# A change to a kernel

A Trainium2 kernel in Tile for eight cores. Each change is traced through the code before it is run; then its result is given, and at the end why.

## The inputs

From the reference program:

~~~python
kernel_name = 'mk_xattn_ffn_d1_seqx_r4_282c24'
~~~

The reference program's inputs, by name, type and shape, before any split over the cores:

~~~text
x: bfloat16 [32, 256, 256]
ctx_1024: bfloat16 [32, 120, 256]
L0_xattn_Wq: bfloat16 [256, 256]
L0_xattn_Wk: bfloat16 [256, 256]
L0_xattn_Wv: bfloat16 [256, 256]
L0_xattn_Wp: bfloat16 [256, 256]
L0_xattn_bp: bfloat16 [256]
L0_ffn_norm_weight: bfloat16 [256]
L0_ffn_router_weight: bfloat16 [16, 256]
L0_ffn_router_bias: bfloat16 [16]
L0_ffn_fc1_weight: bfloat16 [16, 1024, 256]
L0_ffn_fc1_bias: bfloat16 [16, 1024]
L0_ffn_fc2_weight: bfloat16 [16, 256, 1024]
L0_ffn_fc2_bias: bfloat16 [16, 256]
~~~

## The kernel

This version passes the check below. Parts that the changes do not touch are left out, as marked.

~~~python
import numpy as np
import ml_dtypes
import concourse.replica_groups as rgs
from concourse import mybir, bass
from concourse.libnrt import PhysicalAddress
AF = mybir.ActivationFunctionType
ALU = mybir.AluOpType
AX = mybir.AxisListType
BF = mybir.dt.bfloat16
F32 = mybir.dt.float32
F16 = mybir.dt.float16
I32 = mybir.dt.int32
U32 = mybir.dt.uint32
CORES = ("core_a", "core_b", "hbm")
GROUP = [list(range(8))]
SCALE = 0.25
EPS = 1e-5
SAFE = 75.0
LIST = 128
ROW = 272
YROW = 260
NROUNDS = 6
FIRST = (0.02, 0.05, 0.075, 0.095, 0.115, 0.14, 0.2)
NT = 7
NDV = 4
EDGES = (-1.0,) + FIRST + (1.0,)
def const_tables():
# ... lines 28 to 47 left out
    late = {
# ... lines 49 to 68 left out
        "ubase": (f32([-128.0 * u for u in range(8)]), F32),
        "pw8": (f32([8.0 ** (1 - q) for q in range(NROUNDS + 1)]), F32),
    }
    return early, late
def input_shard_spec():
    return {
        "x": (CORES, None, None),
        "ctx_1024": (CORES, None, None),
        "L0_ffn_fc1_weight": (CORES, None, None),
        "L0_ffn_fc1_bias": (CORES, None),
        "L0_ffn_fc2_weight": (CORES, None, None),
        "L0_ffn_fc2_bias": (CORES, None),
    }
def kernel(tc, ins, outs):
    nc = tc.nc
    V, S, G, T = nc.vector, nc.scalar, nc.gpsimd, nc.tensor
# ... lines 85 to 87 left out
    zrows = nc.dram_tensor("zrows", [8, 128, 8, ROW], BF)
    ydr = [nc.dram_tensor(f"ydr{e}", [4097, YROW], BF) for e in range(2)]
    with nc.allow_low_precision(reason="counts up to 128 are exact in bf16"), tc.sbuf_pool(name="sb", bufs=1) as sb, tc.sbuf_pool(name="wk", bufs=2) as wk, \
            tc.psum_pool(name="ps", bufs=1) as pp:
        def m_ps(shape, dt=F32, name="m", tag=None):
            return pp.tile(shape, dt, name=name, tag="m", bufs=3)
        def s_ps(name="s"):
            return pp.tile([128, 2, 512], F32, name=name, tag="s", bufs=2)
        const = {}
        def load_consts(table, name):
# ... lines 98 to 107 left out
            t = sb.tile([128, at], F32, name=name)
            nc.sync.dma_start(out=t[:], in_=src[:])
            for k, (o, n, dt) in spans.items():
                v = t[:, o:o + n]
                const[k] = v if dt == F32 else v.bitcast(dt)
        early, late = const_tables()
        xt = sb.tile([128, 4, 2, 256], BF, name="xt")
        wq = sb.tile([128, 2, 256], BF, name="wq")
        wk_ = sb.tile([128, 2, 256], BF, name="wk_")
        wv = sb.tile([128, 2, 256], BF, name="wv")
        wpx = sb.tile([128, 2, 288], BF, name="wpx")
        ctx = sb.tile([120, 4, 256], BF, name="ctx")
        small = sb.tile([18, 256], BF, name="small")
# ... lines 121 to 135 left out
        bpx = sb.tile([1, 288], BF, name="bpx")
        nc.sync.dma_start(out=bpx[:, 0:256], in_=ins["L0_xattn_bp"].rearrange("(o d) -> o d", o=1))
        rb = sb.tile([1, 16], BF, name="rb")
        nc.sync.dma_start(out=rb[:], in_=ins["L0_ffn_router_bias"].rearrange("(o d) -> o d", o=1))
        wn = sb.tile([128, 4, 2048], BF, name="wn", tag="wnsel")
        w1n = [wn[:, e].rearrange("p (c d) -> p c d", c=8) for e in range(2)]
        w2n = [wn[:, 2 + e].rearrange("p (c f) -> p c f", c=2) for e in range(2)]
        b1 = sb.tile([128, 2, 8], BF, name="b1")
        b1f = sb.tile([128, 2, 8], F32, name="b1f")
        b2b = sb.tile([128, 2, 256], BF, name="b2b")
# ... lines 146 to 149 left out
        fin = sb.tile([128, 8, 8, 256], BF, name="fin")
        nc.sync.dma_start(out=b2b[:], in_=ins["L0_ffn_fc2_bias"].rearrange("(o e) d -> o e d", o=1).to_broadcast([128, 2, 256]))
        pidc = sb.tile([128, 1], F32, name="pidc")
# ... lines 153 to 155 left out
        onesb = sb.tile([128, 128], BF, name="onesb")
        V.memset(onesb[:], 1.0)
        warm = sb.tile([128, 1], F32, name="warm")
        S.activation(out=warm[:], in_=onesb[:, 0:1], func=AF.Exp)
        ET = mybir.EngineType
        busy = sb.tile([128, 512], BF, name="busy")
        V.memset(busy[:], 0.0)
        wmt = pp.tile([128, 512], F32, name="wmt", tag="wm", bufs=1)
        def pe_busy(n):
            for _ in range(n):
                T.matmul(wmt[:], lhsT=onesb[:], rhs=busy[:], start=True, stop=True)
        ctxT = [sb.tile([128, 4, 120], BF, name=f"ctxT{c}") for c in range(2)]
        kT = [[[sb.tile([128, 240], BF, name=f"kT{o}{a}{q}") for q in range(2)] for a in range(2)] for o in range(2)]
        wqc = sb.tile([128, 2, 256], BF, name="wqc")
        st1 = [sb.tile([128, 2, 6], F32, name=f"st1{b}") for b in range(4)]
        mv1 = [sb.tile([128, 2, 2], F32, name=f"mv1{b}") for b in range(4)]
        veps = [sb.tile([128, 2], F32, name=f"veps{b}") for b in range(4)]
        rstd = [sb.tile([128, 2], F32, name=f"rstd{b}") for b in range(4)]
        rsh = [sb.tile([128, 2, 2], BF, name=f"rsh{b}") for b in range(4)]
        xT = [sb.tile([128, 2, 256], BF, name=f"xT{b}") for b in range(4)]
        qT = [sb.tile([128, 2, 256], BF, name=f"qT{b}") for b in range(4)]
        vz = [sb.tile([120, 16, 17], BF, name=f"vz{b}") for b in range(4)]
        pb = [None] * 4
        held = {}
        late_acts = []
        deferring = [False]
        def act(fn):
            if deferring[0]:
                late_acts.append(fn)
            else:
                fn()
        def flush_acts():
            for fn in late_acts:
                fn()
            late_acts.clear()
        def split(dst_hi, dst_lo, src):
            V.tensor_copy(dst_hi, src)
            V.tensor_tensor(out=dst_lo, in0=src, in1=dst_hi, op=ALU.subtract)
        def stage_bn(b):
            for h in range(2):
                V.bn_stats(out=st1[b][:, h, :], in_=xt[:, b, h, :])
            for h in range(2):
                V.bn_aggr(out=mv1[b][:, h, :], in_=st1[b][:, h, :])
            V.tensor_scalar(out=veps[b][:], in0=mv1[b][:, :, 1], scalar1=EPS, scalar2=None, op0=ALU.add)
            G.tensor_tensor(out=rstd[b][:], in0=veps[b][:], in1=mhalf[:, 0:2], op=ALU.pow)
        def stage_xt(b):
            tp = m_ps([128, 2, 256], BF, "xtp")
            for kc in range(2):
                for h in range(2):
                    T.transpose(tp[:, kc, h * 128:(h + 1) * 128], xt[:, b, h, kc * 128:(kc + 1) * 128], ident)
            act(lambda: S.copy(xT[b][:], tp[:]))
        def stage_rsh(b):
            split(rsh[b][:, 0], rsh[b][:, 1], rstd[b][:])
        def stage_rb(b):
            rp = m_ps([128, 256], F32, "rp")
            for h in range(2):
                for a in range(2):
                    T.matmul(rp[:, h * 128:(h + 1) * 128], lhsT=rsh[b][:, a, h:h + 1].to_broadcast([128, 128]), rhs=ident, start=(a == 0), stop=(a == 1))
            rB = wk.tile([128, 256], F32, name="rB", tag="rB")
            act(lambda: S.copy(rB[:], rp[:]))
            held["rB", b] = rB
        def stage_q(b):
            qp = m_ps([128, 2, 256], F32, "qp")
            for oc in range(2):
                for kc in range(2):
                    T.matmul(qp[:, oc], lhsT=wqc[:, kc, oc * 128:(oc + 1) * 128], rhs=xT[b][:, kc], start=(kc == 0), stop=(kc == 1))
            held["qp", b] = qp
        def stage_qm(b):
            V.tensor_tensor(out=qT[b][:], in0=held["qp", b][:], in1=held["rB", b][:].unsqueeze(1).to_broadcast([128, 2, 256]), op=ALU.mult)
        def stage_v(b):
            vp = m_ps([120, 256], F32, "vp")
            for kc in range(2):
                T.matmul(vp[:], lhsT=ctxT[kc][:, b, :], rhs=wv[:, kc], start=(kc == 0), stop=(kc == 1))
            act(lambda: S.copy(vz[b][:, :, 0:16], vp[:].rearrange("p (h d) -> p h d", d=16)))
        smT = sb.tile([128, 2, 18], F32, name="smT")
        wr = sb.tile([128, 2, 16], F32, name="wr")
        wrb = sb.tile([128, 2, 2, 16], BF, name="wrb")
        wc = sb.tile([128, 2, 16], F32, name="wc")
        sq = sb.tile([128, 2, 16], F32, name="wsq")
        rs = sb.tile([128, 16], F32, name="rs")
        Rsq = sb.tile([128, 1], F32, name="Rsq")
        Re = sb.tile([128, 1], F32, name="Re")
        wpT = sb.tile([128, 2, 256], BF, name="wpT")
        rbb = sb.tile([128, 16], F32, name="rbb")
        bpT = sb.tile([128, 2], BF, name="bpT")
        pws = sb.tile([128, 2, 16], F32, name="pws")
        bws = sb.tile([1, 16], F32, name="bws")
        def stage_router(k):
# ... lines 244 to 265 left out
            elif k == 3:
# ... lines 267 to 283 left out
                split(bpx[:, 256:272], bpx[:, 272:288], bws[:])
            else:
                rt = m_ps([128, 128], F32, "rt4")
                for c in range(2):
                    T.matmul(rt[:, 48:64], lhsT=onesf, rhs=sq[:, c], start=(c == 0), stop=(c == 1))
                T.matmul(rt[:, 112:128], lhsT=onesb[0:1, :], rhs=rb[:], start=True, stop=True)
                V.tensor_scalar(out=rs[:], in0=rt[:, 48:64], scalar1=16.2 * 16.2, scalar2=1e-12, op0=ALU.mult, op1=ALU.add)
                V.tensor_copy(rbb[:], rt[:, 112:128])
# ... lines 292 to 295 left out
        rsum = [sb.tile([128, 16], F32, name=f"rsum{t}") for t in range(8)]
        OT = [sb.tile([128, 2, 128], BF, name=f"OT{t}") for t in range(8)]
        x1 = sb.tile([128, 8, 256], F32, name="x1")
        st2 = sb.tile([128, 8, 6], F32, name="st2")
        mv2 = [sb.tile([128, 2], F32, name=f"mv2{t}") for t in range(8)]
        u2 = [sb.tile([128, 2], F32, name=f"u2{b}") for b in range(4)]
        s2 = sb.tile([128, 8], F32, name="s2")
        rl = [sb.tile([128, 2, 16], F32, name=f"rl{b}") for b in range(4)]
        lge = sb.tile([128, 16, 8], F32, name="lge")
        x1r = sb.tile([128, 8, 256], F32, name="x1r")
        rows = sb.tile([128, 8, ROW], BF, name="rows")
        qkm = sb.tile([128, 2, 2], F32, name="qkm")
        qa = sb.tile([128, 2], F32, name="qa")
        qsq = sb.tile([128, 2, 1024], BF, name="qsq", tag="selq")
        ksq = sb.tile([128, 2, 480], BF, name="ksq", tag="gtk")
        def stage_ksq():
            for oc in range(2):
                for q in range(2):
                    G.tensor_tensor(out=ksq[:, oc, 240 * q:240 * q + 240], in0=kT[oc][0][q][:], in1=kT[oc][1][q][:], op=ALU.add)
                G.tensor_tensor(out=ksq[:, oc], in0=ksq[:, oc], in1=ksq[:, oc], op=ALU.mult)
        def stage_sq(b, eng=G):
            eng.tensor_tensor(out=qsq[:, :, b * 256:(b + 1) * 256], in0=qT[b][:], in1=qT[b][:], op=ALU.mult)
        def stage_bound(w, oc):
            src = ksq if w else qsq
            V.tensor_scalar(out=src[:, oc], in0=src[:, oc], scalar1=1.0, scalar2=0.0, op0=ALU.mult, op1=ALU.max, accum_out=qkm[:, w, oc:oc + 1])
        def stage_safe():
            G.tensor_tensor(out=qa[:], in0=qkm[:, 0], in1=qkm[:, 1], op=ALU.mult)
            G.tensor_tensor(out=qa[:], in0=qa[:], in1=const["phalf"].to_broadcast([128, 2]), op=ALU.pow)
        def stage_safe2():
            hs = sb.tile([128, 2, 8], F32, name="hs")
            V.tensor_tensor(out=hs[:], in0=const["hsel"].unsqueeze(1).to_broadcast([128, 2, 8]), in1=qa[:].unsqueeze(2).to_broadcast([128, 2, 8]), op=ALU.mult)
            held["hs"] = hs
        def stage_safe3():
            hs = held["hs"]
            hp_ = pp.tile([1, 16], F32, name="hsp", tag="s", bufs=2)
            T.matmul(hp_[:], lhsT=onesf[:, 0:1], rhs=hs[:].rearrange("p o h -> p (o h)"), start=True, stop=True)
            hb = sb.tile([1, 1], F32, name="hb")
            V.tensor_reduce(out=hb[:], in_=hp_[:], axis=AX.X, op=ALU.max)
            safe = sb.tile([1, 1], I32, name="safe")
            V.tensor_scalar(out=safe[:], in0=hb[:], scalar1=SAFE / SCALE, scalar2=None, op0=ALU.is_le)
            return safe
        def stage_p_max(t):
            b = t // 2
            h2 = t % 2
            Pq = wk.tile([128, 16, 120], BF, name="Pq", tag="big")
            mr = wk.tile([128, 16], F32, name="mr")
            for oc in range(2):
                for hf in range(2):
                    h0 = oc * 8 + hf * 4
                    sp = s_ps("spq")
                    for par in range(2):
                        for ii in range(2):
                            r0 = 32 * (2 * hf + ii)
                            T.matmul(sp[:, ii, par * 120:(par + 1) * 120], lhsT=qT[b][r0:r0 + 32, oc, h2 * 128:(h2 + 1) * 128], rhs=kT[oc][par][b // 2][r0:r0 + 32, b % 2 * 120:b % 2 * 120 + 120], start=True, stop=True)
                    sv_ = sp[:, :, 0:240].rearrange("p a (c s) -> p a c s", c=2)
                    m4 = mr[:, h0:h0 + 4].rearrange("p (a c) -> p a c", c=2)
                    V.tensor_reduce(out=m4, in_=sv_, axis=AX.X, op=ALU.max)
                    Sx = wk.tile([128, 2, 2, 120], F32, name="Sx", tag="rB")
                    V.tensor_tensor(out=Sx[:], in0=sv_, in1=m4.unsqueeze(3).to_broadcast([128, 2, 2, 120]), op=ALU.subtract)
                    S.activation(out=Pq[:, h0:h0 + 4, :], in_=Sx[:].rearrange("p a c s -> p (a c) s"), func=AF.Exp, scale=SCALE)
            P = wk.tile([120, 16, 128], BF, name="Pm", tag="big")
            for hf in range(2):
                pt = pp.tile([120, 8, 128], BF, name="pmt", tag="s", bufs=2)
# ... lines 359 to 363 left out
        def stage_s(k):
            b, oc, hf = k // 4, k // 2 % 2, k % 2
            sp = s_ps("sp")
            sps[k] = sp
            for par in range(2):
                for ii in range(2):
                    r0 = 32 * (2 * hf + ii)
                    T.matmul(sp[0:120, ii, par * 256:(par + 1) * 256], lhsT=kT[oc][par][b // 2][r0:r0 + 32, b % 2 * 120:b % 2 * 120 + 120], rhs=qT[b][r0:r0 + 32, oc], start=True, stop=True)
        def stage_e(k):
            b = k // 4
            if k % 4 == 0:
                pb[b] = wk.tile([120, 16, 256], BF, name="P", tag="big")
            S.activation(out=pb[b][:, 4 * (k % 4):4 * (k % 4) + 4, :], in_=sps[k][0:120].rearrange("p a (c q) -> p (a c) q", c=2), func=AF.Exp, scale=SCALE)
        def stage_o(t, P, h2, tail=False):
            op = pp.tile([128, 16, 17], F32, name="opt", tag="s", bufs=2) if tail else m_ps([128, 16, 17], F32, "op")
            for h in range(16):
                T.matmul(op[:, h, :], lhsT=P[:, h, h2 * 128:(h2 + 1) * 128], rhs=vz[t // 2][:, h, :], start=True, stop=True)
            On = wk.tile([128, 16, 16], BF, name="On")
            V.reciprocal(rsum[t][:], op[:, :, 16])
            V.tensor_tensor(out=On[:], in0=op[:, :, 0:16], in1=rsum[t][:].unsqueeze(2).to_broadcast([128, 16, 16]), op=ALU.mult)
            held["On", t] = On
        def stage_ot(t, tag="m", bufs=3):
            ot = pp.tile([128, 2, 128], BF, name="otp" + tag, tag=tag, bufs=bufs)
            for c in range(2):
                T.transpose(ot[:, c, :], held["On", t][:, c * 8:(c + 1) * 8, :].rearrange("p h d -> p (h d)"), ident)
            act(lambda: S.copy(OT[t][:], ot[:]))
        def stage_x1(t, h):
            stage_xp(t, h)
            stage_xd(t, h)
        def stage_xp(t, h, res=False):
            xp = m_ps([128, 288], F32, "xp")
            b = t // 2
            held["xp", t] = xp
            for c in range(2):
                T.matmul(xp[:], lhsT=OT[t][:, c, :], rhs=wpx[:, c], start=(c == 0), stop=False)
            for c in range(2):
                T.matmul(xp[:, 256:288], lhsT=xT[b][:, c, h * 128:(h + 1) * 128], rhs=wrb[:, c].rearrange("p a e -> p (a e)"), start=False, stop=False)
            if res:
                T.matmul(xp[:, 0:256], lhsT=ident, rhs=xt[:, b, h], start=False, stop=False)
            T.matmul(xp[:], lhsT=onesb[0:1, :], rhs=bpx[:], start=False, stop=True)
        def stage_xd(t, h, res=False):
            b = t // 2
            xp = held["xp", t]
            if res:
                V.bn_stats(out=st2[:, t, :], in_=xp[:, 0:256])
            else:
                V.tensor_tensor(out=x1[:, t, :], in0=xp[:, 0:256], in1=xt[:, b, h], op=ALU.add)
                V.bn_stats(out=st2[:, t, :], in_=x1[:, t, :])
            V.tensor_reduce(out=rl[b][:, h, :], in_=xp[:, 256:288].rearrange("p (a e) -> p e a", a=2), axis=AX.X, op=ALU.add)
            if res:
                late_acts.append(lambda: S.copy(x1[:, t, :], xp[:, 0:256]))
            V.bn_aggr(out=mv2[t][:], in_=st2[:, t, :])
            V.tensor_scalar(out=u2[b][:, h:h + 1], in0=mv2[t][:, 1:2], scalar1=EPS * EPS / (1.0 + EPS), scalar2=None, op0=ALU.add)
        def stage_s2(b):
            G.tensor_tensor(out=s2[:, 2 * b:2 * b + 2], in0=u2[b][:], in1=mhalf[:, 0:2], op=ALU.pow)
        def stage_rows(t, eng):
            eng.tensor_scalar(out=rows[:, t, 0:256], in0=x1[:, t, :], scalar1=mv2[t][:, 0:1], scalar2=s2[:, t:t + 1], op0=ALU.subtract, op1=ALU.mult)
        lb = sb.tile([128, 8, 16], F32, name="lb")
        mx = sb.tile([128, 8], F32, name="mx")
        pe = sb.tile([128, 8, 16], F32, name="pe")
        sm = sb.tile([128, 8], F32, name="sm")
        rs_ = sb.tile([128, 8], F32, name="rs_")
        def stage_prob(b0, n):
            ts = slice(2 * b0, 2 * b0 + 2 * n)
            m = 2 * n
            for b in range(b0, b0 + n):
                V.tensor_tensor(out=lb[:, 2 * b:2 * b + 2], in0=rl[b][:], in1=s2[:, 2 * b:2 * b + 2].unsqueeze(2).to_broadcast([128, 2, 16]), op=ALU.mult)
            V.tensor_tensor(out=lb[:, ts], in0=lb[:, ts], in1=rbb[:].unsqueeze(1).to_broadcast([128, m, 16]), op=ALU.add)
            V.tensor_reduce(out=mx[:, ts], in_=lb[:, ts], axis=AX.X, op=ALU.max)
            V.tensor_tensor(out=lb[:, ts], in0=lb[:, ts], in1=mx[:, ts].unsqueeze(2).to_broadcast([128, m, 16]), op=ALU.subtract)
            S.activation(out=pe[:, ts], in_=lb[:, ts], func=AF.Exp)
            V.tensor_reduce(out=sm[:, ts], in_=pe[:, ts], axis=AX.X, op=ALU.add)
            V.reciprocal(rs_[:, ts], sm[:, ts])
            V.tensor_tensor(out=rows[:, ts, 256:272], in0=pe[:, ts], in1=rs_[:, ts].unsqueeze(2).to_broadcast([128, m, 16]), op=ALU.mult)
        def stage_rot(b, eng):
            for g in range(4):
                u0 = 2 * (b ^ g)
                gsl = slice(32 * g, 32 * g + 32)
                eng.tensor_tensor(out=lge[gsl, :, u0:u0 + 2], in0=rl[b][gsl].rearrange("p t e -> p e t"), in1=s2[gsl, 2 * b:2 * b + 2].unsqueeze(1).to_broadcast([32, 16, 2]), op=ALU.mult)
        V.tensor_copy(b1f[:], b1[:])
        w1T = [sb.tile([128, 2, 8, 128], BF, name=f"w1T{e}") for e in range(2)]
        w2T = [sb.tile([128, 8, 256], BF, name=f"w2T{e}") for e in range(2)]
        def stage_wp(e, q, tail=False):
            if q < 2:
                tp = pp.tile([128, 8, 128], BF, name="w1tq", tag="wm", bufs=1) if tail else pp.tile([128, 16, 128], BF, name="w1tp", tag="s", bufs=2)
                for fc in range(8):
                    T.transpose(tp[:, fc, :], w1n[e][:, fc, q * 128:(q + 1) * 128], ident)
            else:
                w2v = w2n[e].rearrange("p c (f k) -> p c k f", k=8)
                tp = pp.tile([128, 8, 256], BF, name="w2tp", tag="s", bufs=2)
                for f4 in range(4):
                    for dc in range(2):
                        T.transpose(tp[:, f4, dc * 128:(dc + 1) * 128], w2v[:, dc, (q - 2) * 4 + f4, :], ident)
            held["w", e, q] = tp
        def stage_we(e, q, js=(0, 1)):
            tp = held["w", e, q]
            for j in js:
                if q < 2:
                    S.activation(out=w1T[e][:, q, 4 * j:4 * j + 4], in_=tp[:, 4 * j:4 * j + 4], func=AF.Copy, scale=smT[:, q, 16:17])
                else:
                    f0 = (q - 2) * 4 + 2 * j
                    S.copy(w2T[e][:, f0:f0 + 2, :], tp[:, 2 * j:2 * j + 2])
        lgs = sb.tile([128, 128], F32, name="lgs")
        def stage_lgt():
            lgt = m_ps([128, 128], F32, "lgt")
            T.transpose(lgt[:], lge[:].rearrange("p e t -> p (e t)"), identf)
            V.tensor_copy(lgs[:], lgt[:])
        for b in range(4):
            G.memset(vz[b][:, :, 16:17], 1.0)
        with tc.manual_schedule(engines={ET.PE, ET.Activation, ET.DVE, ET.Pool}):
            pe_busy(7)
            tp = [m_ps([128, 4, 120], BF, f"ctxp{c}") for c in range(2)]
            for c in range(2):
                for b in range(4):
                    T.transpose(tp[c][:, b, :], ctx[:, b, c * 128:(c + 1) * 128], ident[0:120, 0:120])
            stage_bn(0)
            S.copy(ctxT[1][:], tp[1][:])
            stage_xt(0)
            V.tensor_copy(ctxT[0][:], tp[0][:])
            cm = m_ps([128, 256], F32, "cm")
            for kc in range(2):
                T.matmul(cm[:], lhsT=onesb[:], rhs=wq[:, kc], start=(kc == 0), stop=(kc == 1))
            for kc in range(2):
                V.scalar_tensor_tensor(out=wqc[:, kc], in0=cm[:], scalar=-1.0 / 256, in1=wq[:, kc], op0=ALU.mult, op1=ALU.add)
            stage_rsh(0)
            pe_busy(1)
            def stage_kp(oc, q):
                kp = m_ps([128, 240], F32, "kp")
                for kc in range(2):
                    T.matmul(kp[:], lhsT=wk_[:, kc, oc * 128:(oc + 1) * 128], rhs=ctxT[kc][:, 2 * q:2 * q + 2].rearrange("p b s -> p (b s)"), start=(kc == 0), stop=(kc == 1))
                V.tensor_scalar(out=kT[oc][0][q][:], in0=kp[:], scalar1=meo[:, 0:1], scalar2=None, op0=ALU.mult)
                act(lambda: S.activation(out=kT[oc][1][q][:], in_=kp[:], func=AF.Copy, scale=meo[:, 1:2]))
            stage_kp(0, 0)
            pe_busy(1)
            stage_rb(0)
            stage_q(0)
            stage_qm(0)
            pe_busy(3)
            stage_s(0)
            stage_s(1)
            for k in range(16):
                b, i = divmod(k, 4)
                a = b - 1
                stage_e(k)
                flush_acts()
                deferring[0] = 0 < k < 15
                if i == 0:
                    if b < 2:
                        stage_bn(b + 1 if b == 0 else 3)
                    if b == 0:
                        stage_kp(1, 0)
                        stage_xt(1)
                    else:
                        if b < 3:
                            stage_q(b + 1)
                        stage_o(2 * a, pb[a], 0)
                    if b == 1:
                        stage_router(3)
                elif i == 1:
                    if b == 0:
                        stage_rsh(1)
                        stage_rb(1)
                        stage_q(1)
                        stage_router(0)
                    else:
                        if b < 3:
                            stage_qm(b + 1)
# ... lines 531 to 533 left out
                        stage_v(b)
                        stage_ot(2 * a, "wm", 1)
                        if b == 1:
                            stage_kp(0, 1)
                        elif b == 2:
                            stage_rot(0, V)
                elif i == 2:
                    if b == 0:
                        stage_qm(1)
                        stage_bn(2)
                        stage_v(0)
                        stage_router(1)
                    else:
                        if b == 1:
                            stage_rsh(3)
                        stage_ot(2 * a + 1, "wm", 1)
                        stage_xp(2 * a, 0, b == 3)
                        stage_xd(2 * a, 0, b == 3)
                        if b == 2:
                            stage_sq(3, V)
                        if b == 1:
                            stage_kp(1, 1)
                            stage_router(4)
                else:
                    if b == 0:
                        stage_rsh(2)
                    if b < 2:
                        stage_xt(b + 2)
                        stage_rb(b + 2)
                    if b == 0:
                        stage_router(2)
                    else:
                        if b < 3:
                            stage_x1(2 * a + 1, 1)
                            stage_s2(a)
                    if b == 1:
                        stage_ksq()
                        stage_sq(0)
                        stage_sq(1)
                if k == 12:
                    stage_bound(1, 0)
                    stage_bound(1, 1)
                if k == 13:
                    stage_bound(0, 0)
                    stage_bound(0, 1)
                    stage_safe()
                    stage_rows(0, G)
                    stage_rows(1, G)
                if k < 4:
                    pe_busy(2)
                if k < 14:
                    stage_s(k + 2)
            deferring[0] = False
            stage_o(6, pb[3], 0, True)
            stage_o(7, pb[3], 1, True)
            stage_xp(5, 1, True)
            stage_ot(6)
            stage_xd(5, 1, True)
            stage_s2(2)
            stage_ot(7, "s", 2)
            flush_acts()
            stage_rot(1, V)
            stage_safe2()
            stage_xp(6, 0, True)
            stage_xd(6, 0, True)
            stage_rows(2, G)
            safe_t = stage_safe3()
            stage_xp(7, 1, True)
            flush_acts()
            stage_xd(7, 1, True)
            stage_s2(3)
            flush_acts()
            stage_wp(0, 0, True)
            stage_we(0, 0)
            stage_wp(0, 1)
            stage_we(0, 1)
            stage_rot(2, V)
            stage_rot(3, V)
            stage_lgt()
            stage_wp(0, 2)
            stage_we(0, 2)
            stage_wp(0, 3)
        safe = nc.values_load(safe_t[:], engines=[ET.PE, ET.Activation, ET.DVE, ET.Pool], min_val=0, max_val=1)
        with tc.If(safe == 0, preferred_fallthrough_block=True):
            for t in range(8):
                stage_o(t, stage_p_max(t), 0)
                stage_ot(t)
                stage_x1(t, t % 2)
                if t % 2:
                    stage_s2(t // 2)
                    stage_rot(t // 2, V)
            stage_lgt()
            for t in range(3):
                stage_rows(t, V)
        bdp, bdn, tri, iopos, cu = (const[k] for k in ("bdp", "bdn", "tri", "iopos", "cu"))
        k7, thr, scol, scolh, em, tri16, sh16, rcol, posc = (const[k] for k in ("k7", "thr", "scol", "scolh", "em", "tri16", "sh16", "rcol", "posc"))
        sv = const["sv"].rearrange("p (g q) -> p g q", g=4)
        tri16, sh16, em, rcol = tri16[0:16], sh16[0:16], em[0:16], rcol[0:16]
        T1 = sb.tile([128, NT], F32, name="T1")
        V.tensor_scalar(out=T1[:], in0=const["ftab"], scalar1=Re[:], scalar2=None, op0=ALU.mult)
        dfR = sb.tile([128, NT + 1], F32, name="dfR")
        dwR = sb.tile([128, NT + 1], F32, name="dwR")
        V.tensor_scalar(out=dfR[:], in0=const["dfirst"], scalar1=Re[:], scalar2=None, op0=ALU.mult)
        V.tensor_scalar(out=dwR[:], in0=const["dwid"], scalar1=Re[:], scalar2=None, op0=ALU.mult)
        ge1 = sb.tile([128, NT + 1], F32, name="ge1")
        V.memset(ge1[:], 1.0)
        nullr = sb.tile([1, YROW], BF, name="nullr")
        V.memset(nullr[:], 0.0)
        V.memset(nullr[:, 258:260].bitcast(F32), -1.0)
        for e in range(2):
            nc.sync.dma_start(out=ydr[e][4096:4097, :], in_=nullr[:])
        L = sb.tile([128, 128], F32, name="L")
        SN = sb.tile([16, 16], F32, name="SN")
        yv = [ydr[e][0:4096, :].rearrange("(r p g) f -> p r (g f)", r=8, g=4) for e in range(2)]
        with tc.collective(replica_groups=GROUP, shared_outs=[L[:], zrows[:], SN[:], ydr[0][:], ydr[1][:], fin[:]], sems=11) as cc:
            i0 = cc.remote_dma_broadcast_einops(L[:], lgs[:], remote_sem=cc.sems[0], rearrange="R (S e t) f -> S (e R t) f", sizes={"e": 2, "t": 8})
            for t in range(3, 6):
                stage_rows(t, G)
            stage_rows(6, G)
            stage_rows(7, G)
            stage_prob(0, 4)
            stage_we(0, 3)
            zr = zrows[:].rearrange("r p t f -> p r (t f)")
            i1 = cc.remote_dma_broadcast_einops(zr, rows[:].rearrange("p t f -> p (t f)"), remote_sem=cc.sems[1], repeat="R p f -> S p R f")
            for g in range(4):
                gsl = slice(32 * g, 32 * g + 32)
                if g == 0:
                    nc.sync.dma_start(out=x1r[gsl], in_=x1[gsl])
                else:
                    for v in range(4):
                        w = v ^ g
                        nc.sync.dma_start(out=x1r[gsl, 2 * v:2 * v + 2], in_=x1[gsl, 2 * w:2 * w + 2])
            cc.wait_inc(cc.sems[0], i0, acquire=[L[:]])
            lo = sb.tile([128, 1], F32, name="lo")
            Tt = T1
            st1 = sb.tile([128, 1], F32, name="stw")
            st = sb.tile([128, NROUNDS + 1], F32, name="st")
            with tc.manual_schedule(engines={ET.PE, ET.Activation}):
                for r in range(NROUNDS):
                    cnt = wk.tile([128, NT], BF, name="cnt")
                    for k in range(NT):
                        junk = wk.tile([128, 128], BF, name=f"junk{k}")
                        if k < NDV:
                            V.tensor_scalar(out=junk[:], in0=L[:], scalar1=Tt[:, k:k + 1], scalar2=0.0, op0=ALU.is_ge, op1=ALU.add, accum_out=cnt[:, k:k + 1])
                        else:
                            S.activation(out=junk[:], in_=L[:], func=AF.Sign, bias=Tt[:, k:k + 1], scale=-1.0, accum_out=cnt[:, k:k + 1])
                    if r > 0:
                        stage_we(1, (r - 1) // 2, ((r - 1) % 2,))
                    tot = m_ps([128, NT], F32, "tot")
                    T.matmul(tot[:, 0:NDV], lhsT=bdp, rhs=cnt[:, 0:NDV], start=True, stop=True)
                    T.matmul(tot[:, NDV:NT], lhsT=bdn, rhs=cnt[:, NDV:NT], start=True, stop=True)
                    if r % 2 == 0 or r == NROUNDS - 1:
                        stage_wp(1, (r + 1) // 2)
                    ge = wk.tile([128, NT], F32, name="ge")
                    nge = wk.tile([128, 1], F32, name="nge")
                    if r == 0:
                        jk = wk.tile([128, NT + 1], F32, name="jk")
                        jk2 = wk.tile([128, NT + 1], F32, name="jk2")
                        V.tensor_tensor(out=ge1[:, 0:NT], in0=tot[:], in1=thr, op=ALU.is_ge)
                        V.scalar_tensor_tensor(out=jk2[:], in0=ge1[:], scalar=1.0, in1=dwR[:], op0=ALU.mult, op1=ALU.mult, accum_out=st1[:])
                        V.scalar_tensor_tensor(out=jk[:], in0=ge1[:], scalar=1.0, in1=dfR[:], op0=ALU.mult, op1=ALU.mult, accum_out=lo[:])
                        Tt = wk.tile([128, NT], F32, name="Tt")
                        V.tensor_scalar(out=Tt[:], in0=k7, scalar1=st1[:], scalar2=lo[:], op0=ALU.mult, op1=ALU.add)
                        V.tensor_scalar(out=st[:], in0=const["pw8"], scalar1=st1[:], scalar2=None, op0=ALU.mult)
                    else:
                        V.scalar_tensor_tensor(out=ge[:], in0=tot[:], scalar=1.0, in1=thr, op0=ALU.mult, op1=ALU.is_ge, accum_out=nge[:])
                        if r + 1 < NROUNDS:
                            Tt = wk.tile([128, NT], F32, name="Tt")
                            V.scalar_tensor_tensor(out=Tt[:], in0=st[:, r:r + 1].to_broadcast([128, NT]), scalar=nge[:], in1=Ta[:], op0=ALU.mult, op1=ALU.add)
                        lo2 = wk.tile([128, 1], F32, name="lo2")
                        V.scalar_tensor_tensor(out=lo2[:], in0=nge[:], scalar=st[:, r:r + 1], in1=lo[:], op0=ALU.mult, op1=ALU.add)
                        lo = lo2
                    if r + 2 < NROUNDS:
                        Ta = wk.tile([128, NT], F32, name="Ta")
                        V.tensor_scalar(out=Ta[:], in0=k7, scalar1=st[:, r + 2:r + 3], scalar2=lo[:], op0=ALU.mult, op1=ALU.add)
                for j in range(5, 8):
                    stage_we(1, j // 2, (j % 2,))
            M = sb.tile([128, 128], F32, name="M")
            nb_ = sb.tile([128, 1], BF, name="nb_")
            C = sb.tile([128, 128], F32, name="C")
            Bx = sb.tile([128, 3], F32, name="Bx")
            C16 = sb.tile([128, 128], F16, name="C16")
            oh1 = sb.tile([128, 4, 128], F16, name="oh1")
            oh2 = sb.tile([128, 4, 128], F16, name="oh2")
            v_i = sb.tile([128, 2, 4], I32, name="v_i")
            w_i = sb.tile([128, 2, 4], I32, name="w_i")
            rowi = [sb.tile([128, 4], I32, name=f"rowi{e}") for e in range(2)]
            idxf = sb.tile([128, 2, 4], F32, name="idxf")
            ct = sb.tile([128, 2, 4, 2], F32, name="ct")
            ctu = sb.tile([128, 2, 2], F32, name="ctu")
            cti = sb.tile([128, 2, 4], I32, name="cti")
            bxs = sb.tile([1, 16, 2, 8], F32, name="bxs")
            accs = [[sb.tile([128, 2], F32, name=f"acc{e}{o}") for o in range(2)] for e in range(2)]
            gt = sb.tile([128, 2, 4, ROW], BF, name="gt", tag="gtk")
            zflat = zrows[:].rearrange("r p t f -> (r p t) f")
            gps = {}
            def k_pe(e):
                es = slice(64 * e, 64 * e + 64)
                for o in (1, 0):
                    gp = m_ps([128, 2, 128], F32, "gp") if e == 0 else pp.tile([128, 2, 128], F32, name="gps", tag="s", bufs=2)
                    gps[e, o] = gp
                    for k in range(2):
                        g = 2 * k + o
                        T.matmul(gp[:, k, :], lhsT=oh2[es, g, :], rhs=C16[es, :], start=True, stop=False)
                        T.matmul(gp[:, k, :], lhsT=oh1[es, g, :], rhs=C16[es, :], start=False, stop=True)
                ctp = m_ps([128, 4, 2], F32, "ctp")
                gps[e, 2] = ctp
                for g in range(4):
                    T.matmul(ctp[:, g, :], lhsT=oh2[es, g, :], rhs=cu[es, 0:2], start=True, stop=False)
                    T.matmul(ctp[:, g, :], lhsT=oh1[es, g, :], rhs=cu[es, 0:2], start=False, stop=True)
            def k_acc(e):
                for k in range(2):
                    g = 2 * k + 1
                    junk = wk.tile([128, 128], BF, name=f"jc{g}")
                    S.activation(out=junk[:], in_=gps[e, 1][:, k, :], func=AF.Sign, bias=scolh[:, g:g + 1], scale=-1.0, accum_out=accs[e][1][:, k:k + 1])
                for k in range(2):
                    g = 2 * k
                    junk = wk.tile([128, 128], BF, name=f"jc{g}")
                    V.tensor_scalar(out=junk[:], in0=gps[e, 0][:, k, :], scalar1=scol[:, g:g + 1], scalar2=0.0, op0=ALU.is_le, op1=ALU.add, accum_out=accs[e][0][:, k:k + 1])
            def k_row(e):
                V.tensor_copy(ct[:, e], gps[e, 2][:])
                V.tensor_scalar(out=ctu[:, e], in0=ct[:, e, 1::2, 1], scalar1=512.0, scalar2=None, op0=ALU.add)
                V.scalar_tensor_tensor(out=v_i[:, e, 0::2], in0=accs[e][0][:], scalar=8.0, in1=ct[:, e, 0::2, 1], op0=ALU.mult, op1=ALU.add)
                V.scalar_tensor_tensor(out=v_i[:, e, 1::2], in0=accs[e][1][:], scalar=4.0, in1=ctu[:, e, :], op0=ALU.mult, op1=ALU.add)
                V.tensor_copy(cti[:, e], ct[:, e, :, 0])
                V.tensor_scalar(out=w_i[:, e], in0=v_i[:, e], scalar1=7, scalar2=6, op0=ALU.logical_shift_right, op1=ALU.bitwise_and)
                V.tensor_tensor(out=w_i[:, e], in0=w_i[:, e], in1=v_i[:, e], op=ALU.bitwise_xor)
                V.tensor_tensor(out=rowi[e][:], in0=w_i[:, e], in1=cti[:, e], op=ALU.add)
            def k_idx(e):
                V.tensor_copy(idxf[:, e, 0::2], accs[e][0][:])
                V.tensor_scalar(out=idxf[:, e, 1::2], in0=accs[e][1][:], scalar1=0.5, scalar2=64.0, op0=ALU.mult, op1=ALU.add)
                V.scalar_tensor_tensor(out=idxf[:, e], in0=ct[:, e, :, 1], scalar=128.0, in1=idxf[:, e], op0=ALU.mult, op1=ALU.add)
                V.tensor_tensor(out=idxf[:, e], in0=ct[:, e, :, 0], in1=idxf[:, e], op=ALU.add)
            with tc.manual_schedule(engines={ET.PE, ET.Activation, ET.DVE}):
                V.tensor_scalar(out=M[:], in0=L[:], scalar1=lo[:], scalar2=0.0, op0=ALU.is_ge, op1=ALU.add, accum_out=nb_[:])
                bxp = m_ps([128, 1], F32, "bxp")
                T.matmul(bxp[:], lhsT=tri, rhs=nb_[:], start=True, stop=True)
                V.tensor_tensor_scan(out=C[:], data0=M[:], data1=M[:], initial=0.0, op0=ALU.add, op1=ALU.bypass)
                V.tensor_copy(Bx[:, 2:3], nb_[:])
                V.tensor_copy(Bx[:, 0:1], bxp[:])
                V.tensor_tensor(out=Bx[:, 1:2], in0=Bx[:, 0:1], in1=nb_[:], op=ALU.add)
                V.tensor_scalar(out=oh2[:], in0=sv, scalar1=Bx[:, 0:1], scalar2=None, op0=ALU.is_ge)
                V.tensor_scalar(out=C16[:], in0=C[:], scalar1=Bx[:, 0:1], scalar2=2047.0, op0=ALU.add, op1=ALU.min)
                V.tensor_scalar(out=oh1[:], in0=sv, scalar1=Bx[:, 1:2], scalar2=-1.0, op0=ALU.is_ge, op1=ALU.mult)
                bxt = pp.tile([1, 2, 128], F32, name="bxt", tag="s", bufs=2)
                T.transpose(bxt[:, 0, :], Bx[:, 0:1], identf)
                T.transpose(bxt[:, 1, :], Bx[:, 2:3], identf)
                k_pe(0)
                V.tensor_copy(bxs[:].rearrange("o a v u -> o v a u"), bxt[:].rearrange("o v (a u) -> o v a u", u=8))
# ... lines 783 to 797 left out
            lri = sb.tile([128, 8, 2], I32, name="lri")
            cs = sb.tile([16, 8], F32, name="cs")
            dl = sb.tile([16, 8, 2], F32, name="dl")
            dlh = sb.tile([16, 8, 2, 2], BF, name="dlh")
            base = sb.tile([16, 8], F32, name="base")
            nm = sb.tile([16, 8, 2], F32, name="nm")
            H = sb.tile([16, 8, 128], BF, name="H")
            tot2 = sb.tile([128, 8, 2], F32, name="tot2")
            vld = sb.tile([128, 8, 2], F32, name="vld")
            lr = sb.tile([128, 8, 2], F32, name="lr")
            over = sb.tile([1, 1], I32, name="over")
            ov = sb.tile([1, 1], F32, name="ov")
            def list_pe(k, lp):
                if k == 0:
                    T.matmul(lp[0:16, 0:8], lhsT=tri16, rhs=SN[:, 8:16], start=True, stop=True)
                elif k == 1:
                    T.matmul(lp[0:16, 8:16], lhsT=sh16, rhs=base[:], start=True, stop=True)
                elif k == 2:
                    T.matmul(lp[:, 16:32], lhsT=onesf[0:16, :], rhs=nm[:].rearrange("p u e -> p (u e)"), start=True, stop=True)
                else:
                    for u in range(8):
                        T.matmul(lp[:, 32 + 4 * u:36 + 4 * u], lhsT=H[:, u, :], rhs=dlh[:, u].rearrange("p a e -> p (a e)"), start=True, stop=True)
            def list_dve(k, lp):
                if k == 0:
# ... lines 822 to 830 left out
                elif k == 2:
# ... lines 832 to 834 left out
                    V.tensor_scalar(out=over[:], in0=ov[:], scalar1=float(LIST), scalar2=None, op0=ALU.is_gt)
                else:
                    V.tensor_reduce(out=lr[:], in_=lp[:, 32:64].rearrange("p (u a e) -> p u e a", a=2, e=2), axis=AX.X, op=ALU.add)
                    V.scalar_tensor_tensor(out=lr[:], in0=lr[:], scalar=posc[:, 1:2], in1=vld[:], op0=ALU.add, op1=ALU.mult)
                    V.tensor_scalar(out=lri[:], in0=lr[:], scalar1=4096.0, scalar2=None, op0=ALU.add)
            ub = sb.tile([128, 8], F32, name="ub")
            V.tensor_scalar(out=ub[:], in0=const["ubase"], scalar1=pidc[:], scalar2=None, op0=ALU.subtract)
            def stage_long():
# ... lines 843 to 848 left out
                cps.append(pp.tile([128, 512], F32, name="cplw", tag="wm", bufs=1)[:, 0:257])
                for e in range(2):
                    yl = ydr[e][0:4096, :].rearrange("(q p k) f -> q p k f", q=4, k=8)
                    for q in range(4):
                        big = wk.tile([128, 8, YROW], BF, name="ylong", tag="big")
                        nc.sync.dma_start(out=big[:], in_=yl[q])
                        for k in range(8):
                            sl = wk.tile([128, 8, 128], BF, name="slong", tag="xe")
# ... lines 857 to 859 left out
                for u in range(8):
                    g1 = wk.tile([128, 1], F32, name="g1")
# ... lines 862 to 867 left out
            ysb = [sb.tile([128, 4, YROW], BF, name=f"ysb{e}") for e in range(2)]
            gate = sb.tile([128, 2, 4], F32, name="gate")
            gb = sb.tile([128, 2, 4, 256], F32, name="gb")
# ... lines 871 to 874 left out
            def f_dummy(n):
                for k in range(n):
                    T.matmul(wm[:], lhsT=C16[:], rhs=oh1[:].rearrange("p g q -> p (g q)"), start=True, stop=True)
            def f_xe(e, g, tp):
                for dc in range(2):
                    T.transpose(tp[:, g, dc, :], gt[:, e, g, dc * 128:(dc + 1) * 128], ident)
                V.tensor_copy(xes[e][:, :, g * 128:(g + 1) * 128], tp[:, g])
            def f_xe1(tp):
                for g in range(4):
                    for dc in range(2):
                        T.transpose(tp[:, g, dc, :], gt[:, 1, g, dc * 128:(dc + 1) * 128], ident)
                xv = xes[1][:].rearrange("p c (g q) -> p g c q", g=4)
                for k in range(2):
                    V.tensor_copy(xv[:, 2 * k:2 * k + 2], tp[:, 2 * k:2 * k + 2])
            def f_xtile(e):
                xes[e] = wk.tile([128, 2, 512], BF, name="xe", tag="xe")
                return pp.tile([128, 4, 2, 128], BF, name="xetp", tag="m", bufs=3) if e == 0 else pp.tile([128, 4, 2, 128], BF, name="xetq", tag="wm", bufs=1)
            def f_gate(e):
                V.tensor_copy(gate[:, e], gt[:, e, :, bass.ds(pid * 2 + (256 + e), 1)].rearrange("p g o -> p (g o)"))
                V.tensor_copy(ysb[e][:, :, 256], gate[:, e])
                for g in range(4):
                    V.tensor_scalar(out=gb[:, e, g, :], in0=b2b[:, e], scalar1=gate[:, e, g:g + 1], scalar2=None, op0=ALU.mult)
                V.tensor_copy(ysb[e][:, :, 258:260].bitcast(F32).rearrange("p g o -> p (g o)"), idxf[:, e])
            def f_h(e, k, q):
                if k == 0 and q == 0:
                    hTs[e] = wk.tile([128, 2, 8, 256], BF, name="hT", tag="big")
                hp = pp.tile([128, 4, 256], F32, name="hp", tag="s", bufs=2)
                for c in range(4):
                    for dc in range(2):
                        T.matmul(hp[:, c, :], lhsT=w1T[e][:, dc, 4 * q + c, :], rhs=xes[e][:, dc, 256 * k:256 * k + 256], start=(dc == 0), stop=(dc == 1))
                for c in range(4):
                    fc = 4 * q + c
                    S.activation(out=hTs[e][:, k, fc, :], in_=hp[:, c, :], func=AF.Gelu, bias=b1f[:, e, fc:fc + 1], scale=1.0)
            def f_y(e, k, fcs):
                if fcs[0] == 0:
                    yps[e][k] = m_ps([128, 2, 256], F32, f"yp{e}{k}")
                for fc in fcs:
                    for g in range(2):
                        T.matmul(yps[e][k][:, g, :], lhsT=hTs[e][:, k, fc, g * 128:(g + 1) * 128], rhs=w2T[e][:, fc, :], start=(fc == 0 and g == 0), stop=(fc == 7 and g == 1))
            def f_out(e, k):
                for g in (2 * k, 2 * k + 1):
                    V.scalar_tensor_tensor(out=ysb[e][:, g, 0:256], in0=yps[e][k][:, g % 2, :], scalar=gate[:, e, g:g + 1], in1=gb[:, e, g, :], op0=ALU.mult, op1=ALU.add)
            def f_send(e, k):
                w = slice(2 * YROW * k, 2 * YROW * k + 2 * YROW)
                incs.append(cc.remote_dma_broadcast_einops(yv[e][:, :, w], ysb[e][:, 2 * k:2 * k + 2].rearrange("p g f -> p (g f)"), remote_sem=cc.sems[3 + e], repeat="R p f -> S p R f"))
            with tc.manual_schedule(engines={mybir.EngineType.PE, mybir.EngineType.DVE, mybir.EngineType.Activation}):
                wm = pp.tile([128, 512], F32, name="wm2", tag="wm", bufs=1)
# ... lines 922 to 962 left out
            win = sb.tile([128, 2, 8, YROW], BF, name="win")
            Sel = sb.tile([128, 2, 8, 128], BF, name="Sel", tag="selq")
            def gather(e, u):
                G.indirect_dma_start(out=win[:, e, u, :], out_offset=None, in_=ydr[e][:, :], in_offset=bass.IndirectOffsetOnAxis(ap=lri[:, u, e:e + 1].bitcast(U32), axis=0))
            gs = sb.tile([128, 8], F32, name="gs")
            rg_ = sb.tile([128, 8], F32, name="rg_")
            def sel(e, u):
                V.tensor_scalar(out=Sel[:, e, u, :], in0=iopos, scalar1=win[:, e, u, 258:260].bitcast(F32), scalar2=ub[:, u:u + 1], op0=ALU.subtract, op1=ALU.is_equal)
            cps_ = [None] * 8
            def c_sel(u):
                cps_[u] = m_ps([128, 257], F32, "cp")
                sel(1, u)
                for e in range(2):
                    T.matmul(cps_[u][:], lhsT=Sel[:, e, u, :], rhs=win[:, e, u, 0:257], start=(e == 0), stop=(e == 1))
            def c_rcp(u):
                V.tensor_scalar(out=gs[:, u:u + 1], in0=cps_[u][:, 256:257], scalar1=1e-38, scalar2=None, op0=ALU.max)
                V.reciprocal(rg_[:, u:u + 1], gs[:, u:u + 1])
            def c_out(u):
                V.scalar_tensor_tensor(out=fin[:, 0, u, :], in0=cps_[u][:, 0:256], scalar=rg_[:, u:u + 1], in1=x1r[:, u, :], op0=ALU.mult, op1=ALU.add)
            def stage_c(u):
                if u == 0:
                    c_sel(0)
                c_rcp(u)
                if u < 7:
                    c_sel(u + 1)
                c_out(u)
            ov = out.rearrange("(r b) (p h) d -> p b r (h d)", b=4, h=2)
            CH = ((0, 1), (1, 2), (2, 3), (3, 4), (4, 6), (6, 8))
            def arms(v):
                for arm in tc.SwitchCoreId([mybir.EngineType.Pool], n=128):
# ... lines 993 to 995 left out
                    if rank != 0:
                        if v < len(CH):
                            us = slice(*CH[v])
                            pa = PhysicalAddress.from_phys(phys)
                            cc.remote_dma(fin[:, rank, us, :], fin[:, 0, us, :], remote_sem=cc.sems[5 + v], pid=pa.pnc, routing_id=pa.rid, dma_engine_mask=rgs.get_dma_mask_from_physical(arm.pa.phys, phys))
                    else:
                        if v == 0:
                            cc.wait_entry_barrier(synchronizes=[fin[:]])
                        else:
                            us = slice(*CH[v - 1])
                            n = sum(bin(rgs.get_dma_mask_from_physical(rgs.logical_to_physical_core_id(b0 + k), arm.pa.phys)).count("1") for k in range(1, 8))
                            cc.wait_inc(cc.sems[4 + v], n, acquire=[fin[:, :, us, :]])
            def store(v):
                u0, u1 = CH[v]
                for g in range(4):
                    dst = ov[32 * g:32 * g + 32, (u0 // 2) ^ g]
                    if u1 - u0 == 1:
                        dst = dst[:, :, (u0 % 2) * 256:(u0 % 2) * 256 + 256]
                    nc.sync.dma_start(out=dst, in_=fin[32 * g:32 * g + 32, :, u0:u1, :].rearrange("p r h d -> p r (h d)"))
# ... lines 1015 to 1042 left out
~~~

## The check

Each version is built for the chip and then run in the instruction-level simulator with its race detector on. The run must end, and the outputs must be finite and agree with the reference within bounds. A version can fail by a data race, a semaphore race, a deadlock, NaN or inf, wrong values, a read of memory that it has not written, or a refusal by the build. The simulator fills memory that was never written with NaN and refuses most reads of bytes that still belong to an earlier tile. Tile gives a tile its slot at its first write; tiles of one tag take their slots in the order in which the code first writes them, while other ready work may be reordered; a deadlock over slots is found when the kernel is built.

## Change 1, to the kernel above

~~~diff
--- before.py
+++ after.py
@@ -450,7 +450,7 @@
                     T.transpose(tp[:, fc, :], w1n[e][:, fc, q * 128:(q + 1) * 128], ident)
             else:
                 w2v = w2n[e].rearrange("p c (f k) -> p c k f", k=8)
-                tp = pp.tile([128, 8, 256], BF, name="w2tp", tag="s", bufs=2)
+                tp = pp.tile([128, 4, 256], BF, name="w2tq", tag="wm", bufs=1) if tail else pp.tile([128, 8, 256], BF, name="w2tp", tag="s", bufs=2)
                 for f4 in range(4):
                     for dc in range(2):
                         T.transpose(tp[:, f4, dc * 128:(dc + 1) * 128], w2v[:, dc, (q - 2) * 4 + f4, :], ident)
@@ -612,7 +612,7 @@
             stage_lgt()
             stage_wp(0, 2)
             stage_we(0, 2)
-            stage_wp(0, 3)
+            stage_wp(0, 3, True)
         safe = nc.values_load(safe_t[:], engines=[ET.PE, ET.Activation, ET.DVE, ET.Pool], min_val=0, max_val=1)
         with tc.If(safe == 0, preferred_fallthrough_block=True):
             for t in range(8):
@@ -652,7 +652,6 @@
             stage_rows(6, G)
             stage_rows(7, G)
             stage_prob(0, 4)
-            stage_we(0, 3)
             zr = zrows[:].rearrange("r p t f -> p r (t f)")
             i1 = cc.remote_dma_broadcast_einops(zr, rows[:].rearrange("p t f -> p (t f)"), remote_sem=cc.sems[1], repeat="R p f -> S p R f")
             for g in range(4):
@@ -677,13 +676,15 @@
                             V.tensor_scalar(out=junk[:], in0=L[:], scalar1=Tt[:, k:k + 1], scalar2=0.0, op0=ALU.is_ge, op1=ALU.add, accum_out=cnt[:, k:k + 1])
                         else:
                             S.activation(out=junk[:], in_=L[:], func=AF.Sign, bias=Tt[:, k:k + 1], scale=-1.0, accum_out=cnt[:, k:k + 1])
-                    if r > 0:
-                        stage_we(1, (r - 1) // 2, ((r - 1) % 2,))
+                    if r == 0:
+                        stage_we(0, 3)
+                    if r > 1:
+                        stage_we(1, (r - 2) // 2, ((r - 2) % 2,))
                     tot = m_ps([128, NT], F32, "tot")
                     T.matmul(tot[:, 0:NDV], lhsT=bdp, rhs=cnt[:, 0:NDV], start=True, stop=True)
                     T.matmul(tot[:, NDV:NT], lhsT=bdn, rhs=cnt[:, NDV:NT], start=True, stop=True)
-                    if r % 2 == 0 or r == NROUNDS - 1:
-                        stage_wp(1, (r + 1) // 2)
+                    if r in (1, 2, 4, 5):
+                        stage_wp(1, (1, 2, 4, 5).index(r))
                     ge = wk.tile([128, NT], F32, name="ge")
                     nge = wk.tile([128, 1], F32, name="nge")
                     if r == 0:
@@ -706,7 +707,7 @@
                     if r + 2 < NROUNDS:
                         Ta = wk.tile([128, NT], F32, name="Ta")
                         V.tensor_scalar(out=Ta[:], in0=k7, scalar1=st[:, r + 2:r + 3], scalar2=lo[:], op0=ALU.mult, op1=ALU.add)
-                for j in range(5, 8):
+                for j in range(4, 8):
                     stage_we(1, j // 2, (j % 2,))
             M = sb.tile([128, 128], F32, name="M")
             nb_ = sb.tile([128, 1], BF, name="nb_")
~~~

### Trace

1. The diff, hunk by hunk.
 - `stage_wp`, q >= 2: with `tail`, the tile becomes `[128, 4, 256]` BF "w2tq" in tag "wm" (bufs=1); otherwise it stays `[128, 8, 256]` in tag "s" (bufs=2).
 - End of the first manual schedule: `stage_wp(0, 3)` becomes `stage_wp(0, 3, True)`.
 - After `stage_prob(0, 4)`: `stage_we(0, 3)` is removed.
 - Round loop, evacuation: `stage_we(0, 3)` is added at r == 0, and e=1 evacuations begin at r=2 with index r-2.
 - Round loop, transposes: `stage_wp(1, q)` runs at r in (1, 2, 4, 5), instead of 0, 2, 4, 5.
 - After the loop: `range(5, 8)` becomes `range(4, 8)`.
 - No semaphore is named in any changed line.

2. Does the smaller tile hold everything written and read? The writes are `tp[:, f4, dc * 128:(dc + 1) * 128]` with f4 in 0..3 and dc in 0..1, which covers exactly 4 x 256 elements. The reads in `stage_we` for q=3 are `tp[:, 2 * j:2 * j + 2]`, so 0:2 and 2:4. They go to `w2T[0]` at f0 = 4 + 2j, which is 4:6 and 6:8. Every byte read has been written, and the old tile used only its first half.

3. Does PSUM still fit? "w2tq" is 4 * 256 * 2 = 2048 bytes, one bank. Tag "wm" already holds `wmt`, 512 fp32 = 2048 bytes. Three "m" slots of one bank, two "s" slots of two banks and one "wm" bank make 8 banks, as before.

4. Are the transposes and reads legal? The transposes write BF from BF input, with unit step, 128-element runs and 4-byte starts. The Trainium skill's PSUM page says a two-byte transpose writes pairs as one word and lands right where every pair is an aligned word; that holds here. ScalarE reads BF from PSUM at even offsets, which is allowed for any dtype at its element size. The bank belongs to this one tile, so the transposes' clearing of has_written bits disturbs no open accumulation.

5. Who holds the single "wm" slot when "w2tq" is first written? In code order the tag's tiles are `wmt` (last written by `pe_busy(2)` at k=3), the "otpwm" tiles from k=5 to k=14, then "w1tq" from `stage_wp(0, 0, True)`, then "w2tq". "w1tq" is read only by `stage_we(0, 0)`, both j values. That call stands on the ACT queue right after its transposes and well before `stage_wp(0, 3, True)`. So PE waits at "w2tq" for two ACT instructions that depend on nothing later on PE. No cycle arises.

6. Does something need "wm" between the write and the moved read? The printed code runs without a gap from `stage_wp(0, 3, True)` to r == 0. The fallback `tc.If` uses `stage_p_max` (tag "s" in its printed tiles, four lines left out), `stage_o` without tail (tag "m"), `stage_ot(t)` with default tag "m", `stage_x1` and `stage_lgt` (tag "m"). The next printed "wm" tiles are "cplw" in `stage_long`, "wm2" and "xetq", all after the round loop in code. The slot is released after the two copies at r=0, so those requests come later than the release.

7. What does leaving "s" do to the fallback? Before, `stage_wp(0, 3)` kept one "s" slot across the If. Now "w2tp" for (0, 2) has been read by `stage_we(0, 2)` in the first schedule, so both "s" slots are free. The fallback has more room, not less.

8. Is the moved `stage_we(0, 3)` ordered after its writer? `held["w", 0, 3]` is set by `stage_wp(0, 3, True)`, with no rebinding before r=0. Tile tracks the read-after-write on that tile and issues the wait from PE to ACT. `w2T[0][:, 4:8]` has its readers in `f_y`, much later in code, and they wait on the ACT writes by the same tracking.

9. Can the ACT order in the rounds block? At r=0 ACT runs Sign for k = 4, 5, 6, which need `L` (after `cc.wait_inc(cc.sems[0], i0, acquire=[L[:]])`) and `T1`. Then come the two copies. PE runs the `tot` matmuls, which need `cnt` from DVE and ACT's Sign results. Nothing ACT waits on at r=0 comes from a later PE instruction. The copies come after all three accumulating activations, and each of those writes its own column of `cnt`, so no accumulation is split.

10. Rounds by hand for e=1, tag "s".
 - r=1: no e=1 evacuation; `stage_wp(1, 0)` takes a free slot.
 - r=2: `stage_we(1, 0, (0,))` reads what r=1 wrote; `stage_wp(1, 1)` takes the other slot.
 - r=3: `stage_we(1, 0, (1,))`; slot of q=0 is free afterwards.
 - r=4: `stage_we(1, 1, (0,))`; `stage_wp(1, 2)` takes q=0's slot, released at r=3.
 - r=5: `stage_we(1, 1, (1,))` comes before `stage_wp(1, 3)` in code; PE waits for that ACT instruction, which needs r=5's Sign work, which needs `Tt` from r=4's `tot`, already earlier on PE. No cycle.
 - After the loop: j = 4..7 gives q=2 and q=3, both halves.

11. Is any half evacuated twice or never? r = 2..5 gives j = 0..3, and the tail gives 4..7: eight in all, each once. The `index` call gives q = 0, 1, 2, 3 for r = 1, 2, 4, 5, each before its first read. `held` therefore never misses a key.

12. Does the later "s" user still get its slot? After the loop the slots hold q=2 and q=3. "bxt" waits on the release of q=2, by `stage_we(1, 2, (1,))`, and "gps" on later releases. These ACT instructions stand before the next schedule's ACT work and need only PE transposes already issued. "bxp" and e=0's "gp" are in tag "m", with `tot` slots released by DVE. Nothing circular.

13. Are the sources of the moved transposes still intact? `wn` (tag "wnsel") is last read by `stage_wp(1, 3)` at r=5, the same round as before; `stage_wp(1, 0)` moves one round later, inside that span. `smT[:, q, 16:17]`, the scale for q < 2, is not touched by the diff.

14. Could ACT and PE meet in one PSUM bank unordered? "w2tq" alone has the "wm" bank while live: eight PE transposes, then two ACT reads. Tile orders a same-bank pair of two engines within a tensor, and the slot release orders "wm2" after the reads. The removed `stage_we(0, 3)` carried no wait that others lean on: the `zrows` broadcast reads `rows`, which ACT's copy did not write.

15. Weighing. No fault was found. The riskiest new access is the pair of copies at r == 0 reading a bufs=1 "wm" tile held across the If and the first broadcast. It is closed by `def stage_ot(t, tag="m", bufs=3)`, which keeps the fallback out of "wm", and by "wm2" coming only after the rounds. Lines 922-962 and 1015-1042 are not shown, but they stand after the release. The forecast is that the version passes.

Verdict before the run: it passes the check (chance of passing: 94 in 100).

### Result

The version passed the check.

## Why change 1 passed

A near version deadlocked:

~~~text
concourse.bass_interp.DeadlockException: Deadlock detected!
Tile spq_992 (needed by I-989, BassTileConditionalBlock from kernel.py::617) is waiting for a slot of tag 's' of pool 'ps' (bufs=2); only 1 of that tag's slots is held (by w2tp_966), but this control-flow block can't start until as many are free as its body uses.
If the tiles on a line above must be live at the same time, raise bufs= for their tag or give some of them another tag.
Core 0, ins I-1786, InstRemoteDMABroadcastHostgenTriggerAnt from kernel.py::649 deadlocked waiting for instruction I-1764, InstTensorCopy from kernel.py::470 to complete in instruction I-1786
[cut]
~~~

From that version to this one:

~~~diff
--- before.py
+++ after.py
@@ -451,5 +451,5 @@
             else:
                 w2v = w2n[e].rearrange("p c (f k) -> p c k f", k=8)
-                tp = pp.tile([128, 8, 256], BF, name="w2tp", tag="s", bufs=2)
+                tp = pp.tile([128, 4, 256], BF, name="w2tq", tag="wm", bufs=1) if tail else pp.tile([128, 8, 256], BF, name="w2tp", tag="s", bufs=2)
                 for f4 in range(4):
                     for dc in range(2):
@@ -613,5 +613,5 @@
             stage_wp(0, 2)
             stage_we(0, 2)
-            stage_wp(0, 3)
+            stage_wp(0, 3, True)
         safe = nc.values_load(safe_t[:], engines=[ET.PE, ET.Activation, ET.DVE, ET.Pool], min_val=0, max_val=1)
         with tc.If(safe == 0, preferred_fallthrough_block=True):
@@ -652,5 +652,4 @@
             stage_rows(6, G)
             stage_rows(7, G)
-            stage_we(0, 3, (0,))
             stage_prob(0, 4)
             zr = zrows[:].rearrange("r p t f -> p r (t f)")
@@ -679,5 +678,5 @@
                             S.activation(out=junk[:], in_=L[:], func=AF.Sign, bias=Tt[:, k:k + 1], scale=-1.0, accum_out=cnt[:, k:k + 1])
                     if r == 0:
-                        stage_we(0, 3, (1,))
+                        stage_we(0, 3)
                     if r > 1:
                         stage_we(1, (r - 2) // 2, ((r - 2) % 2,))
~~~

The place most likely to break is the tile of `stage_wp(0, 3)`, which lives from the first schedule across `with tc.If(safe == 0, ...)` to its last evacuation in the rounds. The message states the rule: a control-flow block cannot start until as many slots of a tag are free as its body uses. The If body's `stage_p_max` puts "spq" in tag 's' (bufs=2).

In the near version the tile was "w2tp" in 's', and the second half's copy, `stage_we(0, 3, (1,))`, had moved to r == 0, inside the manual schedule and after the Sign activations that read `L`; in the kernel above it stood after the first broadcast too, but outside any manual schedule. The message shows `w2tp_966` holding one 's' slot, the block waiting for `spq_992`, and the broadcast trigger waiting on the tensor copy at line 470, the one in `stage_lgt`, which the If body calls again. The late copy stands on ACT behind Sign work that reads `L`. `cc.wait_inc` itself holds no engine, but those reads of the acquired `L` wait for this core's own broadcast into `L`, and the broadcast waits for the If, so the slot was never freed.

The line that closes it is `tp = pp.tile([128, 4, 256], BF, name="w2tq", tag="wm", bufs=1) if tail else ...` with `stage_wp(0, 3, True)`. 's' is then empty at the If, and the body's printed PSUM tiles use 's' and 'm' only, so holding "wm" across it blocks nothing. 4 * 256 * 2 = 2048 bytes fit the one bank.

On a chip. No chip run of this version is shown, and a pass in the simulator leaves that open.

The trace in hindsight. The forecast was right. Steps 6 and 7 decided it: the fallback's printed tiles take no "wm", and leaving 's' frees both its slots.

Step 7 saw the direction but only as "more room, not less"; it did not state that the block needs all its 's' slots free before it starts, which a tile kept in 's' across the If prevents once the copy moves.

One sentence of step 7 is false: "Before, `stage_wp(0, 3)` kept one "s" slot across the If." The message shows that the body cannot start with even one 's' slot held, and the kernel above passed, so there the slot was free before the block started; its `stage_we(0, 3)` stood outside any manual schedule and could be ordered ahead of the If. Recounted: 2048 bytes, eight banks, j = 0..3 in r = 2..5 and 4..7 after the loop, q = 0..3 at r = 1, 2, 4, 5.

Step 6 rested on four unprinted lines of `stage_p_max`, and steps 6 and 15 on the unprinted lines of the later schedules. The pass settles both for the build.

To carry over. When a PSUM tile's last read is moved into a manual schedule past a Tile If, check which tags the If body uses and whether the tile holds a slot of one: the block starts only when as many slots are free as its body needs.
